# A change to a kernel

A Trainium2 kernel in raw Bass. Each change is traced through the code before it is run; then its result is given, and at the end why.

## The inputs

From the reference program:

~~~python
kernel_name = 'mk_gnn_ffn_d2_gnn_r8_45d8c4'
~~~

The reference program's inputs, by name, type and shape:

~~~text
x: float32 [6250, 256]
src: int32 [100000]
dst: int32 [100000]
edge_type_8: int32 [100000]
L0_gnn_W: float32 [8, 256, 256]
L0_gnn_attn_src: float32 [8, 32]
L0_gnn_attn_dst: float32 [8, 32]
L0_ffn_router_w: float32 [32, 256]
L0_ffn_router_b: float32 [32]
L0_ffn_W1: float32 [32, 256, 64]
L0_ffn_b1: float32 [32, 64]
L0_ffn_W2: float32 [32, 64, 256]
L0_ffn_b2: float32 [32, 256]
L1_gnn_weight: float32 [256, 256]
L1_gnn_attn_l: float32 [4, 64]
L1_gnn_attn_r: float32 [4, 64]
L1_ffn_Wr: float32 [256, 8]
L1_ffn_br: float32 [8]
L1_ffn_ln_g: float32 [8, 256]
L1_ffn_ln_b: float32 [8, 256]
L1_ffn_W1: float32 [8, 256, 1024]
L1_ffn_b1: float32 [8, 1024]
L1_ffn_W2: float32 [8, 1024, 256]
L1_ffn_b2: float32 [8, 256]
~~~

## The kernel

This version passes the check below. Parts that the changes do not touch are left out, as marked.

~~~python
import concourse.bass as bass
from concourse import mybir
from contextlib import ExitStack
F32 = mybir.dt.float32
I32 = mybir.dt.int32
F16 = mybir.dt.float16
BF16 = mybir.dt.bfloat16
ALU = mybir.AluOpType
ACT = mybir.ActivationFunctionType
AX = mybir.AxisListType
P = 128
N = 6250
D = 256
DC = D // P
NT = -(-N // P)
TAIL = N - (NT - 1) * P
NPAD = NT * P
E = 100000
R, H0, HD0 = 8, 8, 32
# ... lines 20 to 23 left out
W0 = D + H0
G = 2
GE = G * P
GROUPS0 = (E + NT * (GE - 1)) // GE + 1
SG = 4
STEPS0 = -(-GROUPS0 // SG)
ST = SG * G
# ... lines 31 to 43 left out
assert BITS ** SG <= 1 << 24 and NT <= BITS
assert STEPS % RING == 0 and WS0 == 4 and GROUPS0 <= STEPS0 * SG <= GT and GC * P >= GT
class Chain:
    def __init__(self, eng, sem):
        self.eng, self.sem, self.n = eng, sem, 0
# ... lines 49 to 52 left out
class Count:
    def __init__(self, stage, name, ahead):
        self.sem, self.ahead = stage.sem(name), ahead
    def start(self, eng):
        eng.sem_inc(self.sem, self.ahead)
    def done(self, eng, t):
        eng.wait_ge(self.sem, t + 1 + self.ahead)
    def slot(self, eng, t):
        eng.wait_ge(self.sem, t + 1)
class Landed:
    def __init__(self, stage, name, slots, dmas=1):
        self.sems, self.step = [stage.sem(f"{name}{u}") for u in range(slots)], 16 * dmas
    def start(self, eng):
        for sem in self.sems:
            eng.sem_inc(sem, self.step)
    def slot(self, eng, i, u):
        eng.wait_ge(self.sems[u], (i + 1) * self.step)
    def all(self, eng, n):
        for u, sem in enumerate(self.sems):
            eng.wait_ge(sem, ((n - u + len(self.sems) - 1) // len(self.sems) + 1) * self.step)
class Stage:
# ... lines 74 to 82 left out
    def sb(self, name, shape, dt=F32, side="left"):
        return self.ctx.enter_context(self.nc.sbuf_tensor(f"{self.name}_{name}", shape, dt, side=side))
    def banks(self, n=8):
        return [self.ctx.enter_context(self.nc.psum_tensor(f"{self.name}_bank{i}", [P, 512], F32)) for i in range(n)]
    def sem(self, name):
        self.sems.append(self.nc.alloc_semaphore(f"{self.name}_{name}"))
        return self.sems[-1]
# ... lines 90 to 97 left out
def flat(ap):
    names = " ".join("abcd"[: len(ap.shape) - 1])
    return ap.rearrange(f"p {names} -> p ({names})")
# ... lines 101 to 122 left out
class Norm:
    def __init__(self, nc, s, k, banks, known=None, work=None):
        self.nc, self.k, self.banks = nc, k, banks
# ... lines 126 to 132 stand in the diff
        self.t_ps = Count(s, "xnT_in_psum", 2)
        self.t_ok = Count(s, "xnT_ready", 2)
    def tile_stats(self, v, ch, t0, t1):
# ... lines 136 to 142 left out
    def statistics(self, v, ch):
# ... lines 144 to 150 left out
        self.xn_ok.start(v)
    def root(self, act):
        act.wait_ge(self.var_ok, 1)
        self.nc.scalar.activation(self.sd[:, :], self.var[:, :], ACT.Sqrt).then_inc(self.sd_ok, 1)
        self.t_ok.start(act)
    def normalise(self, v, t, u):
        self.t_ps.slot(v, t)
        self.nc.vector.tensor_scalar(self.xn[:, u, :], col(self.k.x, t), col(self.mean, t), col(self.rstd, t),
                                     ALU.subtract, ALU.mult).then_inc(self.xn_ok.sem, 1)
    def transpose(self, pe, t, u):
        self.xn_ok.done(pe, t)
        self.t_ok.slot(pe, t)
        for c in range(DC):
            last = self.nc.tensor.transpose(self.banks[u][:, c * P:(c + 1) * P], self.xn[:, u, c * P:(c + 1) * P], self.k.ident[:, :])
        last.then_inc(self.t_ps.sem, 1)
# ... lines 166 to 172 left out
    def lead(self, v, normalise, after):
        normalise(0, 0)
        normalise(1, 1)
        with v.Fori(0, (NT - 3) // 2) as i:
            for u in range(2):
                normalise(i * 2 + u + 2, u)
                after(i, u)
        normalise(NT - 1, 0)
# ... lines 181 to 190 stand in the diff
    ch.link(nc.vector.tensor_tensor(tmp, me, mo, ALU.subtract))
    ch.link(nc.vector.tensor_tensor(tmp, tmp, tmp, ALU.mult))
    ch.link(nc.vector.tensor_scalar(tmp, tmp, 0.25, EPS, ALU.mult, ALU.add))
# ... lines 194 to 203 left out
                                                    skip_runtime_bounds_check_because="the tables are built on the chip, within the bound")[1]
def relation_rows(nc, a, k):
    with Stage(nc, "rows") as s:
# ... lines 207 to 218 stand in the diff
        first, junk = s.sb("first_dst", [NT, NF], I32), s.sb("junk", [P, NF])
        lim, pos, pos_i = s.sb("limit", [NT, 2]), s.sb("position", [NT, 2]), s.sb("position_i", [NT, 2], I32)
        win = s.sb("window", [NT, 2, GE], I32)
        cut, need, need_i = s.sb("cut", [NT, 2]), s.sb("groups_of", [NT, 1]), s.sb("groups_of_i", [NT, 1], I32)
        bl, diag, lines = s.sb("block_line", [NT, 3]), s.sb("diagonal", [NT, 3, NT]), s.sb("block_lines", [P, 3, NT])
# ... lines 224 to 236 left out
        loaded = [s.sem(f"x_loaded{j}") for j in range(4)]
        weights = [s.sem(f"weights_loaded{j}") for j in range(2)]
# ... lines 239 to 245 stand in the diff
        node_ok, node_st, turn_ok, turn_ps, turn_free = (s.sem(n) for n in ("nodes_ready", "nodes_stored", "arrays_ready", "arrays_in_psum", "arrays_kept"))
        seen_in, mask_ok, mask_st = s.sem("node_rows_loaded"), s.sem("masks_ready"), s.sem("masks_stored")
        ends_in, gate_ok, gate_st = s.sem("ends_loaded"), s.sem("gates_ready"), s.sem("gates_stored")
# ... lines 249 to 256 stand in the diff
            eng.wait_ge(cleared, 1)
            with nc.allow_non_contiguous_dma(reason="attention vectors, one word a lane"):
                for h in range(H0):
                    p0 = h * HD0 % P
                    eng.dma_start(ablk[p0:p0 + HD0, h * HD0 // P, j * H0 + h:j * H0 + h + 1],
                                  a[name][h:h + 1, :].rearrange("a b -> b a")).then_inc(attn_in, 16)
        @block.gpsimd
        def _(pool):
# ... lines 265 to 285 left out
            for n in range(WIN0 // MC0):
# ... lines 287 to 297 left out
                parts = [(mask[:, :, 0, 1:GE], d[:, :, 1:GE], d[:, :, 0:GE - 1])] + [
                    (mask[:, :, 1 + j, 0:GE], d, d[:, :, e:e + 1].broadcast_to([P, MC0, GE])) for j, e in enumerate((0, GE - 1))]
                for j, (to, one_, other) in enumerate(parts):
                    nc.gpsimd.tensor_tensor(to, one_, other, ALU.subtract).then_inc(apart_ok, 1)
                for j, (to, one_, other) in enumerate(parts):
                    pool.wait_ge(apart_ok, 3 * n + j + 1)
                    nc.gpsimd.tensor_scalar(to, to, 0.0, None, ALU.is_equal).then_inc(mask_ok, 1)
# ... lines 305 to 308 left out
        def _(sp):
            line = lambda ap: ap.rearrange("(o e) -> o e", o=1)
# ... lines 311 to 317 stand in the diff
                load_x(1)
                sp.dma_start(k.first_s.rearrange("(t o) -> t o", o=1), a["dst"][0:NF * P].rearrange("(t p) -> t p", p=P)[:, 0:1]).then_inc(first_st, 16)
                sp.dma_start(e_row[:, :], a["src"].rearrange("(p e) -> p e", p=EP)).then_inc(edges, 16)
                sp.dma_start(e_type[:, :], a["edge_type_8"].rearrange("(p e) -> p e", p=EP)).then_inc(edges, 16)
                sp.dma_start(line(k.dst_s[0:E]), line(a["dst"])).then_inc(line_st, 16)
                sp.wait_ge(cleared, 4)
                sp.dma_start(line(k.row_s[E:]), ends_i[:, 0, :]).then_inc(line_st, 16)
                sp.dma_start(line(k.dst_s[E:]), ends_i[:, 1, :]).then_inc(line_st, 16)
                sp.wait_ge(first_st, 16)
                sp.dma_start(first[:, :], line(k.first_s).broadcast_to([NT, NF])).then_inc(first_in, 16)
                load_x(2)
                load_x(3)
                sp.wait_ge(cleared, 2)
# ... lines 331 to 397 stand in the diff
            v.wait_ge(iotas, 2)
            ch.link(nc.vector.tensor_copy(lane[:, :], iota_i[:, :]))
# ... lines 400 to 405 left out
            def stats(j):
                v.wait_ge(loaded[j], 16 if j < 3 else 32)
                for t in range(quarter[j], quarter[j + 1]):
                    last = nc.vector.bn_stats(k.stats[:, t, :], k.x[:, t, :])
                ch.link(last)
            def variance(j):
                part = slice(quarter[j], quarter[j + 1])
                moments(nc, ch, *(k.stats[:, part, i] for i in (1, 2, 4, 5)), norm.mean[:, part], norm.var[:, part], norm.tmp[:, part])
                v.sem_inc(norm.var_ok, 1)
            def scales(j):
                part = slice(quarter[j], quarter[j + 1])
                v.wait_ge(norm.sd_ok, j + 1)
                rsqrt_newton(nc, ch, norm.rstd[:, part], norm.tmp[:, part], norm.var[:, part], norm.sd[:, part])
            def edge_rows():
                v.wait_ge(edges, 32)
                ch.link(nc.vector.scalar_tensor_tensor(e_row[:, :], e_row[:, :], float(R), e_type[:, :], ALU.mult, ALU.add))
                v.sem_inc(rows_ok, 1)
            def positions():
# ... lines 424 to 431 left out
            def cuts():
# ... lines 433 to 436 left out
                ch.link(nc.vector.tensor_tensor(need[:, :], cut[:, 1:2], cut[:, 0:1], ALU.subtract))
# ... lines 438 to 442 left out
            def block_lines():
# ... lines 444 to 450 left out
            def groups():
# ... lines 452 to 461 left out
                ch.link(nc.vector.tensor_scalar(got[:, 1, :], got[:, 1, :], float(E), None, ALU.min))
                ch.link(nc.vector.tensor_tensor(got[:, 2, :], got[:, 2, :], got[:, 1, :], ALU.subtract))
# ... lines 464 to 467 left out
            def first_edges():
                v.wait_ge(first_nodes, 32)
                nc.vector.tensor_copy(ends_nf[:, :, :], ends_n[:, :, :]).then_inc(first_ok, 1)
            def keep_first():
                v.wait_ge(first_ps, 1)
# ... lines 473 to 486 stand in the diff
                    nc.vector.tensor_scalar(valid[:, c, :], lane[:, :], got[:, 2, c:c + 1], None, ALU.is_lt)
                ch.link(nc.vector.tensor_copy(turned[:, 0, :, :], g_row[:, :, :]))
            def turn1():
                ch.link(nc.vector.scalar_tensor_tensor(node[:, :, :], g_dst[:, :, :], 1.0, valid[:, :, :], ALU.add, ALU.mult))
                ch.link(nc.vector.tensor_scalar(node[:, :, :], node[:, :, :], -1.0, None, ALU.add))
                for c in range(GC):
                    nc.vector.tensor_scalar(turned[:, 1, c, :], g_dst[:, c, :], got[:, 3, c:c + 1], None, ALU.subtract)
            def turn2():
                ch.link(nc.vector.tensor_scalar(type_i[:, :, :], g_row[:, :, :], R - 1, None, ALU.bitwise_and))
                ch.link(nc.vector.tensor_tensor(turned[:, 1, :, :], turned[:, 1, :, :], valid[:, :, :], ALU.mult))
                ch.link(nc.vector.tensor_scalar(turned[:, 1, :, :], turned[:, 1, :, :], -1.0, None, ALU.add))
            def turn3():
# ... lines 499 to 502 left out
            def keep(n, j):
                to = (k.edge_row, k.minus_local, k.type_f)[n]
                v.wait_ge(turn_ps, n * G + j + 1)
                nc.vector.tensor_scalar(to[:, :].rearrange("p (g j) -> p g j", j=G)[:, :, j], bank[7][:, 0:GT], -1.0 if n == 1 else 1.0, None, ALU.mult).then_inc(turn_free, 1)
            def turn5():
# ... lines 508 to 521 left out
                ch.link(nc.vector.tensor_copy(gate[:, 3, :, 0:WK], h3(nxt[:, :])))
                ch.link(nc.vector.tensor_tensor(link[:, :], link[:, :], one[:, :], ALU.mult))
                ch.link(nc.vector.tensor_tensor(nxt[:, :], nxt[:, :], one[:, :], ALU.mult))
# ... lines 525 to 539 stand in the diff
                if t in turns_at:
                    turns_at[t]()
                if TURN0 <= t < TURN0 + 3 * G:
# ... lines 543 to 548 stand in the diff
                    pe.wait_ge(weights[r // 4], 16)
                if r >= 4:
                    pe.wait_ge(wt_free, r - 3)
                for fc in range(DC):
                    for oc in range(DC):
# ... lines 554 to 559 stand in the diff
                    o = (fc * R + r) * 2 * H0
                    for oc in range(DC):
                        last = nc.tensor.matmul(bank[6][:, o:o + 2 * H0], wn[:, r, oc, fc * P:(fc + 1) * P], ablk[:, oc, :],
                                                start=(oc == 0), stop=(oc == DC - 1))
# ... lines 564 to 597 stand in the diff
                        last = nc.tensor.transpose(bank[7][:, j * P:j * P + NT], ends_nf[:, j, :], k.ident[0:NT, 0:NT])
                    last.then_inc(first_ps, 1)
                if TURN0 <= t < TURN0 + 3 * G:
                    n, j = divmod(t - TURN0, G)
# ... lines 602 to 607 left out
def attend0(nc, a, k):
    with Stage(nc, "sum") as s:
        bank = s.banks()
        pick_b, side_b, w_b, sum_b = bank[0:2], bank[2], bank[3], bank[4:8]
        DVE, PE = mybir.EngineType.DVE, mybir.EngineType.PE
        ring = s.sb("ring", [P, RING * ST, W0])
# ... lines 614 to 617 left out
        rel, kept, part = s.sb("relation", [P, 2, ST, R]), s.sb("kept_relation", [P, ST, R * H0]), s.sb("dst_part", [P, ST, H0])
        score = s.sb("score", [P, 2, G, WK, H0])
        low, raw, seg, diff, ex = (s.sb(n, [P, GE]) for n in ("low", "raw", "segment_max", "under_max", "exp"))
        mask, gate = s.sb("masks", [P, 2, 3, MW]), s.sb("gates", [1, 2, 4, H0, K18])
        ends = s.sb("ends", [1, 2, H0, K18])
        S = H0 * K18 + 2
# ... lines 624 to 635 left out
        off_ok, far_ok, turned, picked, rel_ok, kept_ok, part_ok, scored = (s.sem(n) for n in (
            "lane_distance_ready", "distance_ready", "one_hot_T_ready", "dst_half_in_psum", "relation_ready", "relation_kept", "part_ready", "scored"))
# ... lines 638 to 676 left out
        def _(act):
            act.wait_ge(minus_ok, 1)
            def turn(n):
# ... lines 680 to 685 left out
                nc.scalar.activation(flat(hotT[:, p, :, :]), far[:, p, :], ACT.Relu, scale=-1.0, bias=k.ones[:, 0:1]).then_inc(turned, 1)
            def one_hot(m):
# ... lines 688 to 695 left out
                nc.scalar.activation(flat(hot[:, m % 3, :, :]), off[:, :], ACT.Relu, scale=-1.0, bias=k.ones[:, 0:1]).then_inc(hot_ok, 1)
            def window(w):
# ... lines 698 to 702 left out
                nc.scalar.activation(ring[:, w % 2 * WS0 * ST:(w % 2 + 1) * WS0 * ST, D:W0], w_b[:, 0:GE].rearrange("p (t h) -> p t h", h=H0), ACT.Copy).then_inc(w_ok, 1)
# ... lines 704 to 713 left out
        def _(v):
# ... lines 715 to 720 left out
            lane8 = k.iota[:, 0:R].rearrange("p (o r) -> p o r", o=1).broadcast_to([P, ST, R])
            spread = lambda t, n, w: t[:, n * ST:(n + 1) * ST].rearrange("p (t o) -> p t o", o=1).broadcast_to([P, ST, w])
            def relation(n):
                nc.vector.tensor_tensor(rel[:, n % 2, :, :], spread(k.type_f, n, R), lane8, ALU.is_equal).then_inc(rel_ok, 1)
            def keep(n):
                v.wait_ge(picked, n + 1)
                v.wait_ge(rel_ok, n + 1)
                nc.vector.tensor_tensor(kept[:, :, :].rearrange("p t (r h) -> p t r h", r=R), pick_b[n % 2][:, :].rearrange("p (t r h) -> p t r h", t=ST, r=R),
                                        rel[:, n % 2, :, :].rearrange("p t (r o) -> p t r o", o=1).broadcast_to([P, ST, R, H0]), ALU.mult).then_inc(kept_ok, 1)
            def reduce(n):
                v.wait_ge(kept_ok, n + 1)
                nc.vector.reduce_sum(part[:, :, :], kept[:, :, :].rearrange("p t (r h) -> p t h r", r=R), AX.X).then_inc(part_ok, 1)
            def add_src(n):
# ... lines 734 to 736 left out
                nc.vector.tensor_tensor(score[:, n // WS0 % 2, :, o:o + SG, :], part[:, :, :].rearrange("p (g j) h -> p j g h", j=G),
                                        ring[:, z:z + ST, D:W0].rearrange("p (g j) h -> p j g h", j=G), ALU.add).then_inc(scored, 1)
            def messages(m, half):
                v.wait_ge(w_ok, m // WS0 + 1)
                t0 = m % RING * ST + half * ST // 2
                to = ring[:, t0:t0 + ST // 2, 0:D].rearrange("p t (h d) -> p t h d", h=H0)
                o = (m % WS0 * ST + half * ST // 2) * H0
                by = w_b[:, o:o + ST // 2 * H0].rearrange("p (t h o) -> p t h o", t=ST // 2, o=1).broadcast_to([P, ST // 2, H0, HD0])
                nc.vector.tensor_tensor(to, to, by, ALU.mult).then_inc(msg_ok, 1)
            def add(g, b):
# ... lines 747 to 749 left out
                nc.vector.tensor_tensor(col(k.acc, b), sum_b[g % SG][:, 0:W0], col(k.acc, b), ALU.add).then_inc(added, 1)
            def leaky(w):
                v.wait_ge(score_ps, w + 1)
                nc.vector.tensor_scalar(low[:, :], side_b[:, 0:GE], 0.2, None, ALU.mult).then_inc(low_ok, 1)
                v.wait_ge(low_ok, w + 1)
                nc.vector.tensor_tensor(raw[:, :], side_b[:, 0:GE], low[:, :], ALU.max).then_inc(raw_ok, 1)
# ... lines 756 to 776 left out
            def new_top(w):
# ... lines 778 to 780 left out
                nc.vector.tensor_tensor(drop[:, :], carry[:, 0, 0, :], top[:, :], ALU.subtract).then_inc(drop_ok, 1)
# ... lines 782 to 784 left out
            def under_max(w):
# ... lines 786 to 789 left out
                nc.vector.tensor_tensor(diff[:, :], raw[:, :], seg[:, :], ALU.subtract).then_inc(diff_ok, 1)
# ... lines 791 to 793 left out
            def rescale(w, b):
# ... lines 795 to 799 left out
                to = col(k.acc, b)
# ... lines 801 to 929 left out
class Route:
# ... lines 931 to 937 left out
        experts, top, self.bank = self.K, self.top, bank
# ... lines 939 to 943 left out
        self.work = s.sb("work", [P, NT, K])
# ... lines 945 to 959 left out
    def choose(self, v, ch, t0=0, t1=NT):
# ... lines 961 to 963 left out
        logits, work, at = self.logits[:, t0:t1, :], self.work[:, t0:t1, :], self.at[:, t0:t1]
# ... lines 965 to 1028 left out
        self.low = s.sb("slot_lanes", [P, tiles])
# ... lines 1030 to 1072 left out
def moe0(nc, a, k):
    with Stage(nc, "moe0") as s:
        bank = s.banks()
        CH, AHEAD, XN = 7, 4, 8
# ... lines 1077 to 1088 left out
        y, xi, xT = (space[:, j * 4:(j + 1) * 4, :] for j in range(3))
# ... lines 1090 to 1092 left out
        xn, xnT = space[:, 0:XN, :], space[:, XN:XN + 2, :]
# ... lines 1094 to 1099 left out
        router, loaded, loaded_b, rw_ps, rw_ok = (s.sem(n) for n in ("router_loaded", "weights_loaded", "biases_loaded", "router_in_psum", "router_ready"))
        x_in = [s.sem(f"x_loaded{u}") for u in range(AHEAD)]
        dve, mean_ok, node_ok, stat_ok, var_ok, sd_ok = (s.sem(n) for n in ("dve", "mean_ready", "x_ready", "stats_ready", "var_ready", "sd_ready"))
        xn_ok, t_ps, t_ok, lg_ps, lg_ok = (s.sem(n) for n in ("xn_ready", "xnT_in_psum", "xnT_ready", "logits_in_psum", "logits_ready"))
# ... lines 1104 to 1108 left out
        x_ok, h_ps, h_ok, ht_ps, ht_ok, y_ps, y_add, y_ok = (Count(s, n, 4) for n in (
# ... lines 1110 to 1129 left out
        def _(sp):
# ... lines 1131 to 1140 left out
            for c in range(CHUNKS):
# ... lines 1142 to 1146 left out
                for t in range(c * CH, (c + 1) * CH):
                    sp.wait_ge(xn_ok, t + 1)
# ... lines 1149 to 1151 left out
            sp.dma_start(flat(b2[:, :, :]), v.broadcast_to([P, v.shape[1]])).then_inc(loaded_b, 16)
# ... lines 1153 to 1158 left out
        def _(act):
            act.dma_start(rw_n[:, :], a["L0_ffn_router_w"]).then_inc(router, 16)
            act.dma_start(rb[:, :], a["L0_ffn_router_b"].rearrange("(o e) -> o e", o=1).broadcast_to([P, E0])).then_inc(router, 16)
            for c in range(DC):
                act.dma_start(w1[:, c, :, :], a["L0_ffn_W1"][:, c * P:(c + 1) * P, :].rearrange("e p h -> p e h")).then_inc(loaded, 16)
            v = a["L0_ffn_b1"].rearrange("e h -> (e h)").rearrange("(o n) -> o n", o=1)
            act.dma_start(flat(b1[:, :, :]), v.broadcast_to([P, v.shape[1]])).then_inc(loaded, 16)
            for c in range(CHUNKS):
# ... lines 1167 to 1169 left out
                for t in range(c * CH, (c + 1) * CH):
                    act.wait_ge(t_ps, t + 1)
                    if t >= 2:
                        act.wait_ge(lg_ps, t - 1)
                    nc.scalar.activation(xnT[:, t % 2, :], bank[t % 2][:, 0:D], ACT.Copy).then_inc(t_ok, 1)
# ... lines 1175 to 1177 left out
            def columns(t, u):
                x_ps.done(act, t)
                nc.scalar.activation(xT[:, u, :], bank[2 * u + 1][:, D:2 * D], ACT.Copy).then_inc(x_ok.sem, 1)
# ... lines 1181 to 1192 left out
        def _(v):
# ... lines 1194 to 1212 left out
            def normalise(t):
                if t >= XN:
                    v.wait_ge(t_ps, t - XN + 1)
                    v.wait_ge(written[t % XN], 16 * (t // XN))
                nc.vector.tensor_scalar(xn[:, t % XN, :], k.x[:, t, :], mean[:, t:t + 1], rstd[:, t:t + 1], ALU.subtract, ALU.mult).then_inc(xn_ok, 1)
# ... lines 1218 to 1259 left out
            v.wait_ge(loaded, 3 * 16)
            v.wait_ge(loaded_b, 2 * 16)
            all_written(v)
            with v.Fori(0, T // 4) as i:
                e = registers(nc, mybir.EngineType.DVE, route.expert[0:1, bass.ds(i * 4, 4)], E0 - 1)
                for u in range(4):
                    h_ps.done(v, i * 4 + u)
                    nc.vector.tensor_tensor(hid[:, u, 0:F0], bank[2 * u][:, 0:F0], col(b1, e[u]), ALU.add).then_inc(h_ok.sem, 1)
# ... lines 1268 to 1272 left out
        def _(pe):
# ... lines 1274 to 1278 left out
            def rows_turned(t):
                pe.wait_ge(xn_ok, t + 1)
                if t >= 2:
                    pe.wait_ge(t_ok, t - 1)
                for c in range(DC):
                    last = nc.tensor.transpose(bank[t % 2][:, c * P:(c + 1) * P], xn[:, t % XN, c * P:(c + 1) * P], k.ident[:, :])
                last.then_inc(t_ps, 1)
            def product(t):
                n, j = divmod(t, CH)
                pe.wait_ge(t_ok, t + 1)
# ... lines 1289 to 1302 left out
            pe.wait_ge(loaded, 3 * 16)
# ... lines 1304 to 1306 left out
            def turn(i, slot):
                u = slot % 4
                pe.wait_ge(tile_in[slot], (i + 1) * 16)
# ... lines 1310 to 1312 left out
            def four(n, i, half):
                e = registers(nc, mybir.EngineType.PE, route.expert[0:1, bass.ds(n, 4)], E0 - 1)
                for u in range(4):
# ... lines 1316 to 1319 left out
                    last.then_inc(h_ps.sem, 1)
# ... lines 1321 to 1335 left out
class Weights:
# ... lines 1337 to 1343 left out
        self.w1 = [s.sb(f"w1_{n}", [P, DC, E1 * F1], F16) for n in ("high", "low")]
# ... lines 1345 to 1354 left out
    def load(self, sp, n):
        if n >= 3:
            sp.wait_ge(self.low_ok, n - 2)
        _, to, src = self.part(n)
        sp.dma_start(to, src).then_inc(self.staged[n % 3], 16)
    def high(self, act, n):
        to, src, _ = self.part(n)
        act.wait_ge(self.staged[n % 3], 16 * (n // 3 + 1))
        self.nc.scalar.activation(to()[0], src, ACT.Copy, scale=WS).then_inc(self.high_ok, 1)
    def low(self, v, n):
        to, src, _ = self.part(n)
        v.wait_ge(self.high_ok, n + 1)
        high, low = to()
        self.nc.vector.scalar_tensor_tensor(low, src, WS, high, ALU.mult, ALU.subtract).then_inc(self.low_ok, 1)
PIECES, AHEAD = 2 * E1, 3
def attend1(nc, a, k):
    with Stage(nc, "gnn1") as s:
        bank = s.banks()
        CH, SLOTS, SETS = 7, 8, 4
# ... lines 1374 to 1376 left out
        xn, xT = s.sb("xn", [P, 2, D]), s.sb("xnT", [P, 2, D])
# ... lines 1378 to 1385 left out
        loaded, cleared, wt_ps, wt_ok, v_ps, v_ok = (s.sem(n) for n in ("weights_loaded", "cleared", "wT_in_psum", "wT_ready", "v_in_psum", "v_ready"))
        brought = [s.sem(f"expert_rows_gathered{u}") for u in range(SLOTS)]
        node_ok, stat_ok, var_ok, sd_ok, dve = (s.sem(n) for n in ("x_summed", "stats_ready", "var_ready", "sd_ready", "dve"))
        xn_ok, t_ps, t_ok, xt_ps = (s.sem(n) for n in ("xn_ready", "xnT_in_psum", "xnT_ready", "products_in_psum"))
        g_ok, stored = s.sem("rows_ready"), [s.sem(f"rows_stored{u}") for u in range(SLOTS)]
        tables = s.sem("tables_written")
        arrived = [s.sem(f"arrived{g}") for g in range(SETS)]
        used, al_ok, ex_ok, x_ok = s.sem("gathered_used"), s.sem("alpha_ready"), s.sem("exp_ready"), s.sem("x_ready")
# ... lines 1394 to 1413 left out
        def _(pool):
# ... lines 1415 to 1422 left out
            for n in range(GROUPS + 1):
                if n >= SETS:
                    pool.wait_ge(used, n - SETS + 1)
# ... lines 1426 to 1430 left out
        def _(sp):
            sp.dma_start(w[:, :, 0:D], a["L1_gnn_weight"].rearrange("(c p) o -> p c o", p=P)).then_inc(loaded, 16)
            sp.wait_ge(cleared, 1)
            with nc.allow_non_contiguous_dma(reason="short vectors onto partitions"):
                for j, name in enumerate(("L1_gnn_attn_r", "L1_gnn_attn_l")):
                    for h in range(H1):
                        p0 = h * HD1 % P
                        sp.dma_start(ablk[p0:p0 + HD1, h * HD1 // P, j * H1 + h:j * H1 + h + 1],
                                     a[name][h:h + 1, :].rearrange("a b -> b a")).then_inc(loaded, 16)
# ... lines 1440 to 1443 left out
            for t in range(NT):
                sp.wait_ge(g_ok, t + 1)
                sp.dma_start(k.g_tab[t * P:(t + 1) * P, :], g[:, t % SLOTS, :]).then_inc(stored[t % SLOTS], 16)
                sp.dma_start(k.l_tab[t * P:(t + 1) * P, :], g[:, t % SLOTS, D + H1:W]).then_inc(stored[t % SLOTS], 16)
            for u in range(SLOTS):
                sp.wait_ge(stored[u], 32 * ((NT - u + SLOTS - 1) // SLOTS))
# ... lines 1450 to 1472 left out
        def _(act):
            def root(c):
                part = slice(c * CH, (c + 1) * CH)
                act.wait_ge(var_ok, c + 1)
                nc.scalar.activation(sd[:, part], var[:, part], ACT.Sqrt).then_inc(sd_ok, 1)
            def keep(t):
                act.wait_ge(t_ps, t + 1)
                if t >= 2:
                    act.wait_ge(xt_ps, t - 1)
                nc.scalar.activation(xT[:, t % 2, :], bank[t % 2][:, 0:D], ACT.Copy).then_inc(t_ok, 1)
            def emit(t):
                act.wait_ge(xt_ps, t + 1)
                if t >= SLOTS:
                    act.wait_ge(stored[t % SLOTS], 32 * (t // SLOTS))
                nc.scalar.activation(g[:, t % SLOTS, :], bank[2 + t % 2][:, 0:W], ACT.Copy).then_inc(g_ok, 1)
# ... lines 1488 to 1497 left out
            def keep1(t):
# ... lines 1499 to 1501 left out
                nc.scalar.activation(xT[:, t % 2, :], bank[t % 2][:, 0:D], ACT.Copy).then_inc(t1_ok, 1)
            def row(t):
# ... lines 1504 to 1506 left out
                nc.scalar.activation(out1[:, t % RING2, 0:D], xn1[:, t % RING2, :], ACT.Identity, scale=rstd2[:, (c + 1) % 2, 1, i:i + 1], bias=off2[:, t:t + 1]).then_inc(row_ok, 1)
# ... lines 1508 to 1531 left out
        def _(v):
# ... lines 1533 to 1549 left out
            def normalise(t):
                if t >= 2:
                    v.wait_ge(t_ps, t - 1)
                nc.vector.tensor_scalar(xn[:, t % 2, :], k.x[:, t, :], mean[:, t:t + 1], rstd[:, t:t + 1], ALU.subtract, ALU.mult).then_inc(xn_ok, 1)
# ... lines 1554 to 1559 left out
            v.wait_ge(wt_ps, 1)
# ... lines 1561 to 1651 left out
            for c, (t0, t1) in enumerate(parts):
                part, half = slice(t0, t1), min(t0 + 4, t1)
# ... lines 1654 to 1698 left out
        def _(pe):
# ... lines 1700 to 1731 left out
            def turn1(t):
# ... lines 1733 to 1759 left out
XS, WS, HS = 64.0, 256.0, 64.0
def experts1(nc, a, k):
    with Stage(nc, "moe1") as s:
        bank = s.banks()
        Q = MC // 2
        route, DVE, PE, SC = k.route1, mybir.EngineType.DVE, mybir.EngineType.PE, mybir.EngineType.Activation
# ... lines 1766 to 1772 left out
        xh = [s.sb(f"x_{n}", [P, 2, DC, B1], F16) for n in ("high", "low")]
        hg = s.sb("hidden", [P, Q, 2 * B1])
        hh = [s.sb(f"hidden_{n}", [P, 2, MC, B1], F16) for n in ("high", "low")]
# ... lines 1776 to 1782 left out
        h_ps, hg_ok, hs_ok = Count(s, "hidden_in_psum", Q), Count(s, "hidden_ready", Q), Count(s, "hidden_split", Q)
# ... lines 1784 to 1819 left out
        def _(act):
# ... lines 1821 to 1826 left out
            def scale(t, u):
# ... lines 1828 to 1832 left out
            def turn(t, u, e):
                x_ps.done(act, t)
                xs_ok.slot(act, t)
                for c in range(DC):
                    last = nc.scalar.activation(xe[:, u, c, :], bank[4 + u][:, c * B1:(c + 1) * B1], ACT.Identity,
                                                scale=col(lg[:, c, :], e), bias=col(lb[:, c, :], e))
                last.then_inc(xe_ok.sem, 1)
            def gelu(t, u, e):
                for q in range(Q):
                    h_ps.done(act, Q * t + q)
                    hs_ok.slot(act, Q * t + q)
                    for m in range(2):
                        last = nc.scalar.activation(hg[:, q, m * B1:(m + 1) * B1], bank[q][:, m * B1:(m + 1) * B1], ACT.Gelu,
                                                    scale=1.0 / (XS * WS), bias=col(b1[:, :, 2 * q + m], e))
# ... lines 1847 to 1862 left out
        def _(v):
# ... lines 1864 to 1892 left out
            def split_h(t, u):
                for q in range(Q):
# ... lines 1895 to 1897 left out
                    f, high, low = hg[:, q, :], *(flat(part[:, u, 2 * q:2 * q + 2, :]) for part in hh)
# ... lines 1899 to 1918 left out
        def _(pe):
# ... lines 1920 to 1928 left out
            passes = ((0, 0), (0, 1), (1, 0))
# ... lines 1930 to 1987 left out
        k.iota, k.ident, k.before, k.ones = (s.sb(n, [P, P]) for n in ("iota", "ident", "before", "ones"))
# ... lines 1989 to 1998 left out
                k.dst_half = g.sb("dst_half", [P, NT, R * H0])
# ... lines 2000 to 2029 left out
~~~

## The check

Each version is built for the chip and then run in the instruction-level simulator with its race detector on. The run must end, and the outputs must be finite and agree with the reference within bounds. A version can fail by a data race, a semaphore race, a deadlock, NaN or inf, wrong values, a read of memory that it has not written, or a refusal by the build. The simulator fills memory that was never written with NaN and refuses most reads of bytes that still belong to an earlier tile.

## Change 1, to the kernel above

~~~diff
--- before.py
+++ after.py
@@ -126,7 +126,6 @@
         self.mean, self.rstd = known or (s.sb("mean", [P, NT]), s.sb("rstd", [P, NT]))
         self.tmp, self.var, self.sd = (s.sb(n, [P, NT]) for n in ("tmp", "var", "sd"))
         self.xn = s.sb("xn", [P, 2, D]) if work is None else work[:, 0:2, :]
-        self.xT = s.sb("xnT", [P, 2, D]) if work is None else work[:, 2:4, :]
         self.dve = s.sem("dve")
         self.var_ok, self.sd_ok = s.sem("var_ready"), s.sem("sd_ready")
         self.xn_ok = Count(s, "xn_ready", 2)
@@ -181,10 +180,6 @@
         after((NT - 3) // 2, 0)
         after((NT - 3) // 2, 1)
         after((NT - 1) // 2, 0)
-    def keep(self, act, t, u, used):
-        self.t_ps.done(act, t)
-        used.slot(act, t)
-        self.nc.scalar.activation(self.xT[:, u, :], self.banks[u][:, 0:D], ACT.Copy).then_inc(self.t_ok.sem, 1)
 def moments(nc, ch, me, ve, mo, vo, mean, var, tmp):
     ch.link(nc.vector.tensor_tensor(tmp, me, mo, ALU.add))
     ch.link(nc.vector.tensor_scalar(mean, tmp, 0.5, None, ALU.mult))
@@ -207,12 +202,18 @@
         bank = s.banks()
         norm = Norm(nc, s, k, bank[0:2])
         EP, EL = 125, E // 125
-        NF, TURN0 = E // P, 18
+        NF, TURN0 = E // P, 22
         iota_i, col_i = s.sb("iota_i", [P, GE], I32), s.sb("col_i", [P, 1], I32)
         lane = s.sb("lane", [P, GE])
         wn = s.sb("w_natural", [P, R, DC, D])
         ablk = s.sb("attn_blocks", [P, DC, 2 * H0])
-        wx, wd = s.sb("w_rows", [P, DC, R, W0]), s.sb("w_dst", [P, DC, R * H0])
+        HW, CW = R * W0, R * W0 + R * H0
+        PW = 2 * (-(-CW // 10))
+        pieces = [(o, min(o + PW, CW)) for o in range(0, CW, PW)]
+        NP = len(pieces)
+        assert NP == 5 and pieces[-1][0] < HW and PW <= 512
+        wcat = [s.sb(f"w_{n}", [P, DC, CW], F16) for n in ("high", "low")]
+        xh = [s.sb(f"xnT_{n}", [P, 2, D], F16) for n in ("high", "low")]
         hb = s.sb("h_rows", [P, 2, R, W0])
         ends_i, ends_f = s.sb("line_end_i", [1, 2, 2 * GE], I32), s.sb("row_zero", [1, GE])
         e_row, e_type = (s.sb(n, [EP, EL], I32) for n in ("edge_rows", "edge_type"))
@@ -239,7 +240,8 @@
         quarter = [0, 6, 18, 33, NT]
         attn_in, edges, rows_ok, line_st, first_st, first_in = (s.sem(n) for n in (
             "attn_vectors_loaded", "edges_loaded", "edge_rows_ready", "lines_stored", "first_stored", "first_loaded"))
-        wt_ps, wt_free, v_ps, v_ok, wx_ok = (s.sem(n) for n in ("wT_in_psum", "wT_bank_free", "v_in_psum", "v_ready", "w_rows_ready"))
+        wt_ps, wt_hi, wt_free, v_ps, v_hi, v_ok = (s.sem(n) for n in ("wT_in_psum", "wT_high", "wT_split", "v_in_psum", "v_high", "v_split"))
+        x_hi = s.sem("xnT_high")
         pos_ok, wins, need_ok, start_ps, diag_ok, lines_ps = (s.sem(n) for n in (
             "positions_ready", "windows_gathered", "groups_counted", "starts_in_psum", "diagonals_ready", "lines_in_psum"))
         at_ok, grouped, block_st, block_in = s.sem("edges_of_groups"), s.sem("groups_gathered"), s.sem("blocks_stored"), s.sem("blocks_loaded")
@@ -249,8 +251,13 @@
         first_nodes, first_ok, first_ps = s.sem("first_edges_loaded"), s.sem("first_edges_ready"), s.sem("first_edges_in_psum")
         ends_n, ends_nf = (b[0:NT, 0:2 * P].rearrange("t (j p) -> t j p", j=2) for b in (first, junk))
         apart_ok = s.sem("differences_ready")
-        h_ps, h_ok = Count(s, "h_in_psum", 4), Count(s, "h_kept", 4)
-        d_ps, d_ok = Count(s, "dst_half_in_psum", 2), Count(s, "dst_half_kept", 1)
+        h_ps, h_ok = Count(s, "h_in_psum", NP), Count(s, "h_kept", NP)
+        def w_turned(n, r):
+            return (wcat[n][:, :, r * W0:r * W0 + D], bank[2 + r % 4][:, :].rearrange("p (c o) -> p c o", c=DC))
+        def v_turned(n, i):
+            c, j = divmod(i, 2)
+            to = wcat[n][:, c, HW:CW].rearrange("p (r h) -> p r h", r=R) if j else wcat[n][:, c, 0:HW].rearrange("p (r w) -> p r w", r=R)[:, :, D:W0]
+            return to, bank[6][:, 0:DC * R * 2 * H0].rearrange("p (c r j h) -> p c r j h", c=DC, r=R, j=2)[:, c, :, j, :]
         stored = Landed(s, "h_rows_stored", 2)
         block = s.block()
         def vectors(eng, j, name):
@@ -311,7 +318,7 @@
             def load_x(j):
                 t0, t1 = quarter[j], min(quarter[j + 1], NT - 1)
                 sp.dma_start(k.x[:, t0:t1, :], a["x"][t0 * P:t1 * P, :].rearrange("(t p) f -> p t f", p=P)).then_inc(loaded[j], 16)
-            vectors(sp, 0, "L0_gnn_attn_src")
+            stored.start(sp)
             for j in range(2):
                 sp.dma_start(wn[:, j * R // 2:(j + 1) * R // 2], a["L0_gnn_W"][j * R // 2:(j + 1) * R // 2].rearrange("r (c p) f -> p r c f", p=P)).then_inc(weights[j], 16)
             with nc.allow_non_contiguous_dma(reason="the first edge of each run of 128, attention vectors"):
@@ -331,67 +338,77 @@
                 sp.dma_start(k.x[0:TAIL, NT - 1, :], a["x"][(NT - 1) * P:N, :]).then_inc(loaded[3], 16)
                 sp.wait_ge(cleared, 5)
                 sp.dma_start(k.node_tab[0:1, :], ends_f[:, :]).then_inc(node_st, 16)
-                stored.start(sp)
                 for t in range(NT):
-                    sp.wait_ge(h_ok.sem, 8 * t + 8 + 4)
+                    sp.wait_ge(h_ok.sem, NP * t + NP + NP)
                     sp.dma_start(rows(k.h_tab.rearrange("(n r) o -> n (r o)", r=R), t * P, P), flat(hb[:, t % 2, :, :])).then_inc(stored.sems[t % 2], 16)
                     if t == 1:
                         sp.wait_ge(rows_ok, 1)
                         sp.dma_start(k.row_s[0:E].rearrange("(p e) -> p e", p=EP), e_row[:, :]).then_inc(line_st, 16)
-                    if t == 8:
+                    if t == 10:
                         sp.wait_ge(at_ok, 1)
                         sp.dma_start(k.block_tab.rearrange("(c p) -> p c", p=P), blk[:, :]).then_inc(block_st, 16)
-                    if t == 10:
+                    if t == 12:
                         sp.wait_ge(block_st, 16)
                         sp.dma_start(blk_row[:, :], line(k.block_tab)).then_inc(block_in, 16)
-                    if t == 4:
+                    if t == 5:
                         sp.wait_ge(pos_ok, 1)
                         for j, name in enumerate(("dst", "src")):
                             sp.dma_start(ends_n[:, j, :], a[name][0:NPAD].rearrange("(t p) -> t p", p=P)).then_inc(first_nodes, 16)
-                    if t == 16:
+                    if t == 19:
                         sp.wait_ge(node_ok, 1)
                         sp.dma_start(k.node_tab[1:1 + GC * P, :].rearrange("(c p) e -> p c e", p=P), node[:, :, :]).then_inc(node_st, 16)
                         sp.dma_start(k.local_tab.rearrange("(c p) e -> p c e", p=P), local16[:, :, :]).then_inc(node_st, 16)
-                    if t == 19:
+                    if t == 23:
                         sp.wait_ge(node_st, 48)
                         nt = k.node_tab[1:1 + GT, :].rearrange("(w g) e -> w g e", g=WK)
                         sp.dma_start(fst[:, :], nt[:, :, 0]).then_inc(ends_in, 16)
                         sp.dma_start(lst[:, :], nt[:, :, GE - 1]).then_inc(ends_in, 16)
                         sp.dma_start(prv[:, :], k.node_tab[0:GT, :].rearrange("(w g) e -> w g e", g=WK)[:, :, GE - 1]).then_inc(ends_in, 16)
-                    if t == 36:
+                    if t == 43:
                         sp.wait_ge(gate_ok, 1)
                         sp.dma_start(k.gate_tab.rearrange("w j h c -> w (j h c)"), gate[:, :, :, :].rearrange("w j h c -> w (j h c)")).then_inc(gate_st, 16)
                 stored.all(sp, NT)
                 sp.wait_ge(gate_st, 16)
         @block.scalar
         def _(act):
+            act.dma_start(k.x[:, 0:quarter[1], :], a["x"][0:quarter[1] * P, :].rearrange("(t p) f -> p t f", p=P)).then_inc(loaded[0], 16)
+            vectors(act, 0, "L0_gnn_attn_src")
             vectors(act, 1, "L0_gnn_attn_dst")
-            act.dma_start(k.x[:, 0:quarter[1], :], a["x"][0:quarter[1] * P, :].rearrange("(t p) f -> p t f", p=P)).then_inc(loaded[0], 16)
-            for r in range(R):
-                act.wait_ge(wt_ps, r + 1)
-                nc.scalar.activation(wx[:, :, r, 0:D], bank[2 + r % 4][:, :].rearrange("p (c o) -> p c o", c=DC), ACT.Copy).then_inc(wt_free, 1)
-            act.wait_ge(v_ps, 1)
-            got_v = bank[6][:, 0:DC * R * 2 * H0].rearrange("p (c r j h) -> p c r j h", c=DC, r=R, j=2)
-            for c in range(DC):
-                nc.scalar.activation(wx[:, c, :, D:W0], got_v[:, c, :, 0, :], ACT.Copy).then_inc(v_ok, 1)
-                nc.scalar.activation(wd[:, c, :].rearrange("p (r h) -> p r h", r=R), got_v[:, c, :, 1, :], ACT.Copy).then_inc(v_ok, 1)
             def root(j):
                 part = slice(quarter[j], quarter[j + 1])
                 act.wait_ge(norm.var_ok, j + 1)
                 nc.scalar.activation(norm.sd[:, part], norm.var[:, part], ACT.Sqrt).then_inc(norm.sd_ok, 1)
-            root(0)
-            norm.t_ok.start(act)
             h_ok.start(act)
-            norm.keep(act, 0, 0, d_ps)
+            for r in range(R):
+                if r == 4:
+                    root(0)
+                act.wait_ge(wt_ps, r + 1)
+                to, got_w = w_turned(0, r)
+                nc.scalar.activation(to, got_w, ACT.Copy, scale=WS).then_inc(wt_hi, 1)
+            def keep(t):
+                norm.t_ps.done(act, t)
+                if t >= 2:
+                    act.wait_ge(h_ps.sem, NP * t)
+                nc.scalar.activation(xh[0][:, t % 2, :], bank[t % 2][:, 0:D], ACT.Copy, scale=XS).then_inc(x_hi, 1)
+            keep(0)
+            act.wait_ge(v_ps, 1)
+            for i in range(4):
+                to, got_v = v_turned(0, i)
+                nc.scalar.activation(to, got_v, ACT.Copy, scale=WS).then_inc(v_hi, 1)
             for t in range(NT):
                 if t in (3, 10, 16):
                     root((3, 10, 16).index(t) + 1)
                 if t + 1 < NT:
-                    norm.keep(act, t + 1, (t + 1) % 2, d_ps)
+                    keep(t + 1)
                 stored.slot(act, t // 2, t % 2)
-                for r in range(R):
-                    h_ps.done(act, t * R + r)
-                    nc.scalar.activation(hb[:, t % 2, r, :], bank[2 + r % 4][:, 0:W0], ACT.Copy).then_inc(h_ok.sem, 1)
+                line_ = flat(hb[:, t % 2, :, :])
+                for q, (o0, o1) in enumerate(pieces):
+                    h_ps.done(act, t * NP + q)
+                    o1 = min(o1, HW)
+                    last = nc.scalar.activation(line_[:, o0:o1], bank[2 + q][:, 0:o1 - o0], ACT.Copy, scale=1.0 / (XS * WS))
+                    if q == NP - 1:
+                        last = nc.scalar.activation(k.dst_half[:, t, :], bank[2 + q][:, o1 - o0:o1 - o0 + R * H0], ACT.Copy, scale=1.0 / (XS * WS))
+                    last.then_inc(h_ok.sem, 1)
         @block.vector
         def _(v):
             ch = Chain(v, norm.dve)
@@ -473,14 +490,31 @@
                 for j, to in enumerate((k.dst_i, k.src_i)):
                     nc.vector.tensor_copy(to[:, :], bank[7][:, j * P:j * P + NT]).then_inc(first_ok, 1)
                 v.wait_ge(first_ok, 3)
+            def w_low(r):
+                v.wait_ge(wt_hi, r + 1)
+                to, got_w = w_turned(1, r)
+                nc.vector.scalar_tensor_tensor(to, got_w, WS, w_turned(0, r)[0], ALU.mult, ALU.subtract).then_inc(wt_free, 1)
+            def v_low(i):
+                v.wait_ge(v_hi, 4)
+                to, got_v = v_turned(1, i)
+                nc.vector.scalar_tensor_tensor(to, got_v, WS, v_turned(0, i)[0], ALU.mult, ALU.subtract).then_inc(v_ok, 1)
+            def x_low(t):
+                v.wait_ge(x_hi, t + 1)
+                nc.vector.scalar_tensor_tensor(xh[1][:, t % 2, :], bank[t % 2][:, 0:D], XS, xh[0][:, t % 2, :], ALU.mult, ALU.subtract).then_inc(norm.t_ok.sem, 1)
+            norm.xn_ok.start(v)
+            norm.t_ok.start(v)
             stats(0)
             variance(0)
+            for r in range(4):
+                w_low(r)
             scales(0)
-            norm.xn_ok.start(v)
-            d_ok.start(v)
-            def half(t):
-                d_ps.done(v, t)
-                nc.vector.tensor_copy(k.dst_half[:, t, :], bank[6][:, 0:R * H0]).then_inc(d_ok.sem, 1)
+            norm.normalise(v, 0, 0)
+            norm.normalise(v, 1, 1)
+            for r in range(4, R):
+                w_low(r)
+            x_low(0)
+            for i in range(4):
+                v_low(i)
             def turn0():
                 v.wait_ge(grouped, 16 * 2 * GC)
                 for c in range(GC):
@@ -525,15 +559,14 @@
                 ch.link(nc.vector.tensor_copy(gate[:, 0, :, 1:WK + 1], h3(link[:, :])))
                 ch.link(nc.vector.tensor_copy(gate[:, 1, :, 1:WK + 1], h3(nxt[:, :])))
                 v.sem_inc(gate_ok, 1)
-            turns_at = {1: edge_rows, 2: positions, 3: cuts, 5: block_lines, 7: groups, 9: turn0, 11: turn1, 13: turn2, 15: turn3, 26: first_edges, 28: keep_first, 32: turn5}
+            turns_at = {1: edge_rows, 2: positions, 4: cuts, 7: block_lines, 9: groups, 12: turn0, 14: turn1, 16: turn2, 18: turn3, 32: first_edges, 34: keep_first, 39: turn5}
             stats_at = {0: (stats, 1), 1: (variance, 1), 3: (scales, 1), 6: (stats, 2), 8: (variance, 2), 10: (scales, 2),
                         12: (stats, 3), 14: (variance, 3), 16: (scales, 3)}
-            norm.normalise(v, 0, 0)
-            norm.normalise(v, 1, 1)
             for t in range(NT):
+                if t + 1 < NT:
+                    x_low(t + 1)
                 if t + 2 < NT:
                     norm.normalise(v, t + 2, t % 2)
-                half(t)
                 if t in stats_at:
                     stage, j = stats_at[t]
                     stage(j)
@@ -543,6 +576,8 @@
                     keep(*divmod(t - TURN0, G))
         @block.tensor
         def _(pe):
+            norm.t_ps.start(pe)
+            h_ps.start(pe)
             pe.wait_ge(consts, 1)
             for r in range(R):
                 if r % 4 == 0:
@@ -554,6 +589,7 @@
                         last = nc.tensor.transpose(bank[2 + r % 4][:, fc * D + oc * P:fc * D + (oc + 1) * P],
                                                    wn[:, r, oc, fc * P:(fc + 1) * P], k.ident[:, :])
                 last.then_inc(wt_ps, 1)
+            norm.transpose(pe, 0, 0)
             pe.wait_ge(attn_in, 16 * 2 * H0)
             for fc in range(DC):
                 for r in range(R):
@@ -564,34 +600,27 @@
             last.then_inc(v_ps, 1)
             pe.wait_ge(v_ok, 4)
             pe.wait_ge(wt_free, R)
-            norm.t_ps.start(pe)
-            h_ps.start(pe)
-            d_ps.start(pe)
+            passes = ((0, 0), (0, 1), (1, 0))
             def product(t, u):
                 norm.t_ok.done(pe, t)
-                for r in range(R):
-                    h_ok.slot(pe, t * R + r)
-                    for c in range(DC):
-                        last = nc.tensor.matmul(bank[2 + r % 4][:, 0:W0], norm.xT[:, u, c * P:(c + 1) * P], wx[:, c, r, :],
-                                                start=(c == 0), stop=(c == DC - 1))
+                for q, (o0, o1) in enumerate(pieces):
+                    h_ok.slot(pe, t * NP + q)
+                    for n, (pw, px) in enumerate(passes):
+                        for c in range(DC):
+                            last = nc.tensor.matmul(bank[2 + q][:, 0:o1 - o0], xh[px][:, u, c * P:(c + 1) * P], wcat[pw][:, c, o0:o1],
+                                                    start=(n == 0 and c == 0), stop=(n == 2 and c == DC - 1))
                     last.then_inc(h_ps.sem, 1)
-                d_ok.slot(pe, t)
-                for c in range(DC):
-                    last = nc.tensor.matmul(bank[6][:, 0:R * H0], norm.xT[:, u, c * P:(c + 1) * P], wd[:, c, :],
-                                            start=(c == 0), stop=(c == DC - 1))
-                last.then_inc(d_ps.sem, 1)
-            norm.transpose(pe, 0, 0)
             for t in range(NT):
                 if t + 1 < NT:
                     norm.transpose(pe, t + 1, (t + 1) % 2)
                 product(t, t % 2)
-                if t == 4:
+                if t == 5:
                     pe.wait_ge(need_ok, 1)
                     nc.tensor.matmul(bank[7][0:NT, 0:1], k.before[0:NT, 0:NT], need[:, :], start=True, stop=True).then_inc(start_ps, 1)
-                if t == 6:
+                if t == 8:
                     pe.wait_ge(diag_ok, 1)
                     nc.tensor.matmul(bank[7][:, 8:8 + 3 * NT], k.ones[0:NT, :], diag[:, :, :].rearrange("p j b -> p (j b)"), start=True, stop=True).then_inc(lines_ps, 1)
-                if t == 27:
+                if t == 33:
                     pe.wait_ge(first_ok, 1)
                     pe.wait_ge(turn_free, 3 * G)
                     for j in range(2):
~~~

### Trace

1. The hunks, in order.
- `Norm`: `self.xT` and the method `keep` are removed.
- `TURN0` goes from 18 to 22. `wx`, `wd` give way to fp16 pairs `wcat`, `xh`, with `pieces`.
- Semaphores `wt_hi`, `v_hi`, `x_hi` are added; `wx_ok`, `d_ps`, `d_ok` go; `h_ps`, `h_ok` get `ahead = NP`. Views `w_turned`, `v_turned` are added.
- SP: `vectors(sp, 0)` leaves, `stored.start` moves to the top, the `h_ok` wait and the trip numbers change.
- ACT: the x load comes first, then both `vectors`, high halves, a new `keep`, evacuation by piece from banks 2 to 6, and `k.dst_half`.
- DVE: `w_low`, `v_low`, `x_low` are added, `t_ok.start` moves here, `half` goes, `turns_at` shifts.
- PE: starts move to the top, `transpose(0)` moves earlier, `product` runs three passes per piece, trips become 5, 8, 33.

2. Shapes. W0 = 264, HW = 2112, CW = 2176, PW = 2·218 = 436. The pieces start at 0, 436, 872, 1308, 1744; the last ends at 2176, width 432. The assert holds: NP = 5, 1744 < 2112, 436 ≤ 512. For q = 4 ACT cuts `o1` to 2112, so bank 6 columns 0:368 go to `line_[1744:2112]` and 368:432 go to `k.dst_half`. Column r·264 + o of `wcat` matches `flat(hb)`, and `HW:CW` holds (r h) as `wd` did.

3. Space. Old: `wx` 16896 + `wd` 512 + `xT` 2048 = 19456 bytes. New: `wcat` 2·2·2176·2 = 17408 + `xh` 2·2·256·2 = 2048, also 19456. Three semaphores go and three come.

4. Who writes `wcat` before PE reads it? `w_turned` covers r·264 to r·264 + 256 for r = 0 to 7 and both c. `v_turned` with i = 0 to 3 covers columns 256:264 of each r, and `HW:CW`, for c = 0, 1. Both halves are complete. PE waits `v_ok` 4 and `wt_free` 8. `w_low(r)` waited `wt_hi` r + 1 and `v_low` waited `v_hi` 4, so the high halves are covered through DVE.

5. Operands. The three `scalar_tensor_tensor` calls take one PSUM input and one SBUF input and write fp16 to SBUF. The Trainium skill's "PSUM — Partial Sum Buffer" allows VectorE one tensor input from PSUM and restricts narrow writes only into PSUM. The matmuls have two fp16 operands and an fp32 bank. `XS` and `WS` are module names, bound before the call. Any builder setting around fp16 matmuls would lie in lines left out, as do lines 166 to 172 of `Norm`.

6. Can ACT, DVE and PE meet in one weight bank? Bank 2 + r % 4: PE writes, ACT reads after `wt_ps` r + 1, DVE reads after `wt_hi` r + 1, PE rewrites for r ≥ 4 after `wt_free` r − 3. For r = 4 that is `wt_free` 1, from `w_low(0)`, the last reader of bank 2. Bank 6: ACT's four reads precede DVE's through `v.wait_ge(v_hi, 4)`, and `product(0)` piece 4 follows `pe.wait_ge(v_ok, 4)`.

7. The prologue, for a cycle. DVE runs both starts, `stats(0)`, `variance(0)`, `w_low(0..3)`, which need only ACT r = 0 to 3. `scales(0)` needs `root(0)`, issued at r = 4, which needs `var_ok` 1, already given. `normalise(0)` and `(1)` need `t_ps` 1 and 2, met by the start of 2 at the top of PE. PE r = 4 to 7 have `wt_free` 1 to 4. `transpose(0)` needs `xn_ok` 3 and `t_ok` 1. Then `keep(0)`, `x_low(0)`, `v_ps`, `v_hi`, `v_ok` follow in a line.

8. Banks 0 and 1 and `xh`. `keep(t)` waits `t_ps` t + 3, which is 2 plus t + 1 transposes. `x_low(t)` reads the bank after `x_hi` t + 1. `transpose(t)` waits `t_ok` t + 1: for t = 2 that is 3, the start plus `x_low(0)`; for t = 48 it is 49, after `x_low(46)`. Is `xh[0][:, t % 2]` overwritten under `product(t − 2)`? `act.wait_ge(h_ps.sem, NP * t)`: at t = 2, 10 = 5 + 5 pieces of tile 0; at t = 20, 100 = 5 + 95, tiles 0 to 18; at t = 48, 240 = 5 + 235, tiles 0 to 46. `xh[1]` is written behind `x_hi`, so it inherits that wait. The read of `xh[0]` by `x_low(t − 2)` precedes `product(t − 2)` through `t_ok.done`. This wait replaces the removed `used.slot`.

9. Product banks. `h_ok.slot` waits 5t + q + 1. For t = 0 that is 1 to 5, met by the start; for t = 1, q = 0 it is 6, the copy of bank 2 in tile 0; for t = 48, q = 4 it is 245, piece 4 of tile 47. `h_ps.done` waits 5t + q + 6, the piece itself. Each bank holds one group of six matmuls with `start` on the first only. The Trainium skill's "TensorE: Matmul & The Clock Gate" has matmuls ending in program order, so the increment on the last covers the group.

10. Piece 4 has two activations and only the second increments `h_ok`. Can SP's store read `hb` early? SP waits 5t + 10: at t = 0, 10 = 5 + 5; at t = 48, 250 = 5 + 245. The last increment is attached to an engine instruction behind the `hb` copy in the same ScalarE queue, which the PSUM page calls strict FIFO, and fires on completion. The order rests on that queue. `stored.slot(act, t // 2, t % 2)` still guards the rewrite of `hb`, and `stored.start` now only comes sooner.

11. The shifted trips. DVE trip t opens with `x_low(t + 1)`, which needs PE at the start of trip t, so a PE wait at the end of trip t needs a DVE event of trip t or earlier. `need_ok` at 5 has `cuts` at 4; `diag_ok` at 8 has `block_lines` at 7; `first_ok` and `turn_free` 6 at 33 have trips 32 and 27; `keep_first` at 34 follows. SP waits sit at 1, 5, 10, 19, 43, against `edge_rows` 1, `positions` 2, `groups` 9, `turn3` 18, `turn5` 39; which stage raises each signal after `rows_ok`, apart from `gate_ok`, is left out. Roots at ACT trips 3, 10, 16 need `variance` at 1, 8, 14 and precede `keep(t + 1)`. `scales(1)` at trip 3 precedes `normalise(6)` at trip 4.

12. The moved loads. `attn_in` still totals 16 DMAs of 16 = 256, each behind `cleared` 1. The load of x tiles 0 to 5 now precedes that wait; the memsets behind `cleared` are left out, and the only printed x load that waits on `cleared` 2 is the tail tile.

13. Values. The passes give high·high, high weight·low x, low weight·high x, and drop low·low, about 2⁻²² relative. The copies undo 64·256. Overflow of fp16 needs a normalised value above 1023, beyond the bound of 16 for 256 features, or a weight above 255.

14. No fault follows from the printed lines. The riskiest new access is the rewrite of `xh` while PE may read it, closed by `act.wait_ge(h_ps.sem, NP * t)`; next is the `hb` copy without its own increment. The remaining doubt lies in omitted lines. The version is expected to pass.

Verdict before the run: it passes the check (chance of passing: 80 in 100).

### Result

The version passed the check. It also gave the right result on a Trainium2 chip.

## Why change 1 passed

A near version failed with a data race:

~~~text
PsumBankConflict: PSUM bank conflict (core 0): DVE READ(rows_bank6) and the earlier Activation READ(rows_bank6) both use PSUM bank 6, partitions 0-31, and nothing orders them: the earlier instruction is Activation instruction #31 and engine DVE is only synchronized with Activation instructions through #28.
Prior Instruction I-408 : ACT Activation out=[dt.float16@rows_w_high_set+4288:[[4352, 128], [1, 64]]] in=[dt.float32@rows_bank6_set+136:[[512, 128], [16, 8], [1, 8]], 0, 256, 0] func=ActivationFunctionType.Copy  update:S[rows_v_high]++1
[cut]
~~~

From that version to this one (the hunks that bear on the fault; 3 others are left out):

~~~diff
--- before.py
+++ after.py
@@ -407,5 +406,8 @@
                     h_ps.done(act, t * NP + q)
                     o1 = min(o1, HW)
-                    nc.scalar.activation(line_[:, o0:o1], bank[2 + q][:, 0:o1 - o0], ACT.Copy, scale=1.0 / (XS * WS)).then_inc(h_ok.sem, 1)
+                    last = nc.scalar.activation(line_[:, o0:o1], bank[2 + q][:, 0:o1 - o0], ACT.Copy, scale=1.0 / (XS * WS))
+                    if q == NP - 1:
+                        last = nc.scalar.activation(k.dst_half[:, t, :], bank[2 + q][:, o1 - o0:o1 - o0 + R * H0], ACT.Copy, scale=1.0 / (XS * WS))
+                    last.then_inc(h_ok.sem, 1)
         @block.vector
         def _(v):
@@ -494,5 +496,5 @@
                 nc.vector.scalar_tensor_tensor(to, got_w, WS, w_turned(0, r)[0], ALU.mult, ALU.subtract).then_inc(wt_free, 1)
             def v_low(i):
-                v.wait_ge(v_hi, i + 1)
+                v.wait_ge(v_hi, 4)
                 to, got_v = v_turned(1, i)
                 nc.vector.scalar_tensor_tensor(to, got_v, WS, v_turned(0, i)[0], ALU.mult, ALU.subtract).then_inc(v_ok, 1)
@@ -515,8 +516,4 @@
             for i in range(4):
                 v_low(i)
-            def half(t):
-                h_ps.done(v, t * NP + NP - 1)
-                o = HW - pieces[-1][0]
-                nc.vector.tensor_scalar(k.dst_half[:, t, :], bank[6][:, o:o + R * H0], 1.0 / (XS * WS), None, ALU.mult).then_inc(d_ok.sem, 1)
             def turn0():
                 v.wait_ge(grouped, 16 * 2 * GC)
@@ -576,5 +573,4 @@
                 if t in turns_at:
                     turns_at[t]()
-                half(t)
                 if TURN0 <= t < TURN0 + 3 * G:
                     keep(*divmod(t - TURN0, G))
~~~

Bank 6 was the likeliest place to break. ScalarE reads it four times for the high halves of `v_turned`, and VectorE reads it four times in `v_low`. The Trainium skill's "PSUM — Partial Sum Buffer" gives the rule: two engines on one bank and quadrant at once collide, read against read and disjoint columns included. `v.wait_ge(v_hi, 4)` holds every VectorE read behind all four ScalarE reads.

The near version waited `v_hi, i + 1`, so `v_low(0)` could start after ScalarE's first read. The message shows this: DVE is synchronized through Activation #28, and I-408 is #31, three later. I-408 increments `rows_v_high`, writes `rows_w_high_set+4288` (2176 + 2112, c = 1 at `HW`) and reads bank 6 from 136 (128 + 8), so it is i = 3. The message as printed does not name the DVE instruction; it is likely `v_low(0)`. Message and skill page agree. `w_low(r)` keeps `wt_hi, r + 1` safely because each r has one ScalarE read, and PE next writes its bank only after `wt_free` r + 1 or more.

The near version's `half(t)` also read bank 6 on VectorE after `h_ps.done` alone, unordered against ScalarE's copy of piece 4: likely a second conflict, which the printed message does not report. In the passing version ScalarE writes `k.dst_half` itself.

The trace in hindsight. Step 6 decided it: "ACT's four reads precede DVE's through `v.wait_ge(v_hi, 4)`". Step 14 did not rank that line among the riskiest, though the near version failed there.

Step 12 is incomplete in "the only printed x load that waits on `cleared` 2 is the tail tile": SP's `load_x(2)` and `load_x(3)` follow `sp.wait_ge(cleared, 4)`, a higher count of the same semaphore. Only tiles 0 to 17 load ahead of any `cleared` wait.

Steps 5, 11 and 12 rested on left-out lines, and step 13 assumed weights below 255. The pass settles these for the test's inputs, and it accepts step 10's `hb` copy that has no increment of its own.

To carry over. When a change gives one PSUM bank a reader on ScalarE and a reader on VectorE, check that the second engine waits for the count that covers all of the first engine's reads of that bank before PE next writes it, not only the read of its own columns.
